# A change to a kernel

A Trainium2 kernel in Tile. Each change is traced through the code before it is run; then its result is given, and at the end why.

## The kernel

This version passes the check below. Parts that the changes do not touch are left out, as marked.

~~~python
from contextlib import ExitStack
import concourse.bass as bass
import concourse.tile as tile
from concourse import mybir
from concourse.bass import ds
from concourse.masks import make_identity
from concourse._compat import with_exitstack
F32 = mybir.dt.float32
I32 = mybir.dt.int32
BF16 = mybir.dt.bfloat16
AF = mybir.ActivationFunctionType
OP = mybir.AluOpType
AX = mybir.AxisListType
ET = mybir.EngineType
NP = 125
P = 128
K = 8
W = 64
D = 64
# ... lines 20 to 26 stand in the diff
SB = 8
SIGMAS = 4.5
LR = 112
RI = 32
EPS = 1e-5
MAGIC = 1597463007.0
@with_exitstack
def gcn_then_mesh_gnn_kernel(ctx: ExitStack, tc: tile.TileContext, a: dict, out: bass.AP):
    nc = tc.nc
    N, F = a["xT"].shape[1], a["xT"].shape[0]
    NB = N // NP
    NT = a["dstT"].shape[1]
    NG = NT // K
    TI, ITS = GI * K, NG // GI
    NACC = N + NR
    CB = 4
    NCH = NB // CB
    CN = CB * NP
    KP = K // 2
    assert N == NB * NP and NB == NCH * CB and NT == ITS * TI
    dram = ctx.enter_context(tc.tile_pool(name="dram", bufs=1, space=bass.MemoryType.DRAM))
    const = ctx.enter_context(tc.tile_pool(name="const", bufs=1))
    NS, NBK = RL // P, -(-N // 256)
    REAL = a["srcR"].shape[1]
    last_group = [min(int((c + 1) * CN * (NR * REAL / N) / (K * P) + 1.6), NG - 1) for c in range(NCH)]
    reach = {}
    for r in range(RI):
        for j in range(NS):
            ends = []
            for at, own, side in ((j * P, r / RI, -1), ((j + 1) * P, (r + 1) / RI, 1)):
                at, other = min(at, REAL), REAL - N / NR
                q = min(at / other if at / other < own else max((at - N / NR) / other, own), 1.0)
                q += side * SIGMAS * (q * (1 - q) / other) ** 0.5
                ends.append(min(max(int(q * N), 0), N - 1) // 256)
            reach[r, j] = ends
    packs, j = [], 0
    while j < NS:
        need = lambda n: max(reach[r, t][1] - reach[r, t][0] + 1 for r in range(RI) for t in range(j, j + n))
        n = max(n for n in range(1, min(5, NS - j) + 1) if n * need(n) * F <= 512)
        packs.append((j, n, need(n)))
        j += n
    half = len(packs) // 2
    packs = sorted(packs[:half], key=lambda p: -p[2]) + sorted(packs[half:], key=lambda p: p[2])
    assert packs[0][2] == packs[-1][2] == max(p[2] for p in packs) <= SB
    blocks_of = [next(sb for j0, n, sb in packs if j0 <= j < j0 + n) for j in range(NS)]
    first_block = {(r, j): min(max((lo + hi + 1 - blocks_of[j]) // 2, 0), NBK - blocks_of[j])
                   for (r, j), (lo, hi) in reach.items()}
    steps = [[next((r for r in range(RI) if first_block[r, j] >= first_block[0, j] + i), RI) for j in range(NS)]
             for i in (1, 2)]
    assert all(first_block[r, j] == first_block[0, j] + sum(r >= s[j] for s in steps) for r, j in reach)
    base_f = dram.tile([NG, 1], F32, name="base_f")
    span_f = dram.tile([NG, 1], F32, name="span_f")
    tab1 = dram.tile([N, F], F32, name="tab1")
    tab2 = dram.tile([N, F], F32, name="tab2")
    rel_d = dram.tile([P, NT], F32, name="rel_d")
    relg_d = dram.tile([NG, 2, KP * P], BF16, name="relg_d")
    mod_d = dram.tile([NR, RL], BF16, name="mod_d")
    rstat_d = dram.tile([NR, 3], F32, name="rstat_d")
    deg_d = dram.tile([4, 2 * NBK * P], F32, name="deg_d")
    dis_d = dram.tile([1, 2 * NBK * P], F32, name="dis_d")
    tabs_p = [dram.tile([N, D], F32, name=f"tab_p{s}") for s in range(2)]
    tabs_q = [dram.tile([N + 1, D], F32, name=f"tab_q{s}") for s in range(2)]
    tabs_q3 = [dram.tile([N + W, 3, D], BF16, name=f"tab_q3{s}") for s in range(2)]
    e1_d = dram.tile([128, NG * KP * P], F32, name="e1_d")
    def bank(name):
        return psum.tile([128, 512], F32, name=f"ps_{name}")
    ident = const.tile([128, 128], F32, name="ident")
    make_identity(nc, ident)
    iow = const.tile([P, W], F32, name="iow")
    nc.gpsimd.iota(iow, pattern=[[1, W]], base=0, channel_multiplier=0,
                   allow_small_or_imprecise_dtypes=True)
    iop = const.tile([128, 1], F32, name="iop")
    for h in range(2):
        nc.gpsimd.iota(iop[h * W:(h + 1) * W, :], pattern=[[0, 1]], base=0, channel_multiplier=1,
# ... lines 101 to 103 left out
    base_row = const.tile([1, NG], I32, name="base_row")
# ... lines 105 to 108 left out
    with tc.tile_pool(name="prep", bufs=2) as prep:
        ldst = prep.tile([P, NT], I32, name="ldst", bufs=1)
        nc.sync.dma_start(ldst, a["dstT"])
        for g0 in range(0, NG, P):
            n = min(P, NG - g0)
# ... lines 114 to 123 left out
            gr = prep.tile([P, 2, KP, P], BF16, name="gr")
# ... lines 125 to 129 left out
        base_bc = prep.tile([P, NG], F32, name="base_bc", bufs=1)
        nc.sync.dma_start(base_bc, base_f.rearrange("g o -> o g").to_broadcast([P, NG]))
        rows = prep.tile([1, 2, NG], F32, name="rows", bufs=1)
# ... lines 133 to 141 left out
        mins = prep.tile([1, NCH, 2], F32, name="mins", bufs=1)
        nc.gpsimd.iota(mins[:, :, 1], pattern=[[CN, NCH]], base=CN, channel_multiplier=0,
                       allow_small_or_imprecise_dtypes=True)
        nc.vector.memset(mins[:, :, 0], float(N))
        for c in range(NCH):
            if last_group[c] < NG - 1:
                nc.vector.tensor_reduce(mins[:, c:c + 1, 0], rows[:, 0, last_group[c] + 1:], axis=AX.X, op=OP.min)
        nc.vector.tensor_tensor(mins[:, :, 0], mins[:, :, 0], mins[:, :, 1], op=OP.is_ge)
        held = prep.tile([1, 1], F32, name="held", bufs=1)
        nc.vector.tensor_reduce(held, mins[:, :, 0], axis=AX.X, op=OP.min)
        nc.vector.tensor_reduce(most, rows[:, 1, :], axis=AX.X, op=OP.max)
        nc.vector.tensor_scalar(tf[:, 0:1], most, float(W), held, op0=OP.is_lt, op1=OP.mult)
# ... lines 154 to 160 left out
        nc.vector.tensor_tensor(rel3, rel3, base_bc[:, :, None].to_broadcast([P, NG, K]), op=OP.subtract)
# ... lines 162 to 174 left out
    with tc.tile_pool(name="sort", bufs=1) as sp, \
# ... lines 176 to 183 left out
        place1 = sp.tile([1, W], BF16, name="place1")
        places = sp.tile([2, W], BF16, name="places")
# ... lines 186 to 214 left out
        def stage(p, c, kin, kout, vin, vout):
# ... lines 216 to 224 left out
            if nb and c == p:
                half = lambda h: lambda t: blocks(t)[:, :, h * p:(h + 1) * p]
                moves.append(exchange(kin, kout, vin, vout, half(0), half(1),
                                      lambda t: part(t, nb * p).rearrange("q (b x) -> q b x", x=p)))
            elif nb:
# ... lines 230 to 234 left out
                moves.append(exchange(kin, kout, vin, vout, half(0), half(1),
                                      lambda t: part(t, nb * n * c).rearrange("q (b m x) -> q b m x", m=n, x=c)))
            if rem:
# ... lines 238 to 243 left out
                if n > 0:
                    half = lambda h: lambda t: t[:, first:tail].rearrange(
                        "q (m h x) -> q m h x", h=2, x=c)[:, :, h, :]
                    moves.append(exchange(kin, kout, vin, vout, half(0), half(1),
                                          lambda t: part(t, n * c).rearrange("q (m x) -> q m x", x=c)))
                if over:
                    moves.append(exchange(kin, kout, vin, vout, lambda t: t[:, tail:tail + over],
# ... lines 251 to 257 left out
        sums, parts, hots = {}, {}, []
        def degrees(i):
            gs = range(i * GD, min((i + 1) * GD, NG))
            rel = placed[i % 2]
            nc.sync.dma_start(rel[0:1, :len(gs), :], relg_d[gs.start:gs.stop].rearrange("(o g) h c -> o g (h c)", o=1))
            for n, g in enumerate(gs):
                if g % DR == 0:
                    ew = sp.tile([P, DR * K], F32, name="dew", bufs=2)
                    nc.sync.dma_start(ew, a["ewT"][:, g * K:(g + DR) * K])
                    wt = sp.tile([P, DR * K, 4], BF16, name="wt", bufs=2)
                    parts3(sp, "dew", ew, [wt[:, :, k] for k in range(3)], nc.gpsimd)
                    nc.gpsimd.memset(wt[:, :, 3:4], 1.0)
                    parts[g // DR] = wt
                off = pp.tile([128, 512], F32, name="ps_st", bufs=2)
                for k in range(K):
                    nc.tensor.matmul(off[:, k * W:(k + 1) * W], rel[:, n, k * P:(k + 1) * P], places,
                                     start=True, stop=True)
                offs = sp.tile([P, K, W], BF16, name="offs", bufs=3)
                nc.scalar.copy(offs, off.rearrange("p (k w) -> p k w", w=W))
                oh = sp.tile([P, K, W], BF16, name="doh", bufs=3)
                nc.gpsimd.tensor_single_scalar(oh, offs, 0.0, op=OP.is_equal)
                hots.append((i, n, g, oh))
                if len(hots) > 1:
                    sum_up(*hots.pop(0))
            if gs.stop == NG:
                sum_up(*hots.pop(0))
        def sum_up(i, n, g, oh):
            if n == 0:
                sums[i] = pp.tile([128, 512], F32, name="ps_sum", bufs=2)
            wt, at = parts[g // DR], g % DR * K
            for k in range(K):
                h, j = divmod(k, KP)
                nc.tensor.matmul(sums[i][0:4, n * W:(n + 1) * W], wt[:, at + 2 * j + h, :], oh[:, k, :],
                                 start=(k == 0), stop=(k == K - 1))
        def add_degrees(i):
            ps = sums.pop(i)
            for n, g in enumerate(range(i * GD, min((i + 1) * GD, NG))):
                at = nc.values_load(base_row[0:1, g:g + 1], engines=[ET.DVE], min_val=0, max_val=N,
                                    skip_runtime_bounds_check_because="a destination is a node's number or N")
                w = deg[:, ds(at, W)]
                nc.vector.tensor_add(w, w, ps[0:4, n * W:(n + 1) * W])
        p, turn, at_stage, parts_of = 1, 0, 0, -(-NG // GD)
        with tc.manual_schedule(engines={ET.PE, ET.DVE, ET.Activation, ET.Pool}):
            nc.gpsimd.memset(deg, 0.0)
            while p < RL:
                c = p
                while c:
# ... lines 305 to 311 left out
        assert at_stage >= parts_of + 2
        nc.sync.dma_start(deg_d, deg[:, :2 * NBK * P])
        k, free = keys[turn], keys[1 - turn]
        tiles = lambda t: t.rearrange("r (j e) -> r j e", e=P)
        nc.vector.tensor_copy(ki, k)
        mod = sp.tile([NR, RL], BF16, name="mod")
        nc.vector.tensor_scalar(kj, ki, 7, 255, op0=OP.arith_shift_right, op1=OP.bitwise_and)
        nc.vector.tensor_copy(mod, kj)
        nc.sync.dma_start(mod_d, mod)
        nc.vector.tensor_single_scalar(kj, ki, 15, op=OP.arith_shift_right)
        nc.vector.tensor_copy(free, kj)
        b0 = sp.tile([NR, NS], F32, name="b0")
        bn = sp.tile([NR, NS], F32, name="bn")
        more = sp.tile([NR, 2, NS], F32, name="more")
        row_i = sp.tile([NR, 1], I32, name="row_i")
        row_f = sp.tile([NR, 1], F32, name="row_f")
        for j in range(NS):
            nc.gpsimd.memset(b0[:, j:j + 1], float(first_block[0, j]))
            nc.gpsimd.memset(bn[:, j:j + 1], float(blocks_of[j]))
            for i in range(2):
                nc.gpsimd.memset(more[:, i, j:j + 1], float(steps[i][j]))
        nc.gpsimd.iota(row_i, pattern=[[0, 1]], base=0, channel_multiplier=1)
        nc.vector.tensor_single_scalar(row_i, row_i, RI - 1, op=OP.bitwise_and)
        nc.vector.tensor_copy(row_f, row_i)
        nc.vector.tensor_scalar(more, more, row_f, None, op0=OP.is_le)
        for i in range(2):
            nc.vector.tensor_add(b0, b0, more[:, i, :])
        nc.vector.tensor_tensor(tiles(free), tiles(free), b0[:, :, None].to_broadcast([NR, NS, P]), op=OP.subtract)
        far_t = sp.tile([NR, NS], F32, name="far_t")
        ends = sp.tile([NR, 2], F32, name="ends")
        nc.vector.tensor_reduce(far_t, tiles(free), axis=AX.X, op=OP.max)
        nc.vector.tensor_sub(far_t, far_t, bn)
        nc.vector.tensor_reduce(ends[:, 0:1], far_t, axis=AX.X, op=OP.max)
        nc.vector.tensor_reduce(ends[:, 1:2], free, axis=AX.X, op=OP.min)
        nc.vector.tensor_scalar(ends[:, 1:2], ends[:, 1:2], -1.0, -1.0, op0=OP.mult, op1=OP.add)
        nc.vector.tensor_reduce(st[:, 2:3], ends, axis=AX.X, op=OP.max)
        nc.vector.tensor_single_scalar(ki, ki, 127, op=OP.bitwise_and)
        nc.vector.tensor_copy(k, ki)
        nc.sync.dma_start(rstat_d, st)
        for t, to in ((free, slot_t), (k, drel_t), (vals[turn], ew_t)):
            for j0 in range(0, NS, 4):
                n = min(4, NS - j0)
                pt = pp.tile([128, 512], F32, name="ps_st", bufs=2)
                for j in range(n):
                    nc.tensor.transpose(pt[:, j * NR:(j + 1) * NR], tiles(t)[:, j0 + j, :], ident)
                nc.scalar.copy(to[:, j0:j0 + n, :], pt[:, :n * NR].rearrange("e (j r) -> e j r", r=NR))
        rstat = sp.tile([1, 3, NR], F32, name="rstat")
        for i in range(3):
            nc.sync.dma_start(rstat[:, i, :], rstat_d[:, i:i + 1].rearrange("r o -> o r"))
        nc.vector.tensor_copy(rbase_row, rstat[:, 0, :])
        far = sp.tile([1, 4], F32, name="far")
        nc.vector.tensor_reduce(far[:, 0:2], rstat[:, 1:3, :], axis=AX.X, op=OP.max)
        nc.vector.tensor_scalar(far[:, 0:1], far[:, 0:1], float(LR), None, op0=OP.is_lt)
        nc.vector.tensor_scalar(far[:, 1:2], far[:, 1:2], -1.0, None, op0=OP.is_le)
        nc.vector.tensor_mul(far[:, 0:1], far[:, 0:1], far[:, 1:2])
        nc.vector.tensor_scalar_mul(far[:, 2:3], far[:, 0:1], float(NR // RI))
        nc.vector.tensor_scalar(far[:, 3:4], far[:, 0:1], float(-ITS), float(ITS), op0=OP.mult, op1=OP.add)
        nc.vector.tensor_copy(trips[:, 2:4], far[:, 2:4])
    psum = ctx.enter_context(tc.tile_pool(name="psum", bufs=2, space=bass.MemoryType.PSUM))
    def pipelined(n, stages, engines=(ET.PE, ET.DVE, ET.Activation)):
        with tc.manual_schedule(engines=set(engines)):
            for at in range(n + len(stages) - 1):
# ... lines 374 to 381 stand in the diff
    def window_sum(oh, offs, g, val, acc, r0, m, later=None):
        ps = bank("seg")
        for k in range(K):
            r = r0
            for v in val(k):
                n = v.shape[1]
                nc.tensor.matmul(ps[r:r + n, :W], v, oh[:, k, :], start=(k == 0), stop=(k == K - 1))
                r += n
        def add():
            at = nc.values_load(offs[0:1, g:g + 1], engines=[ET.DVE], min_val=0, max_val=N,
                                skip_runtime_bounds_check_because="a destination is a node's number or N, and "
                                "the windows behind it are held to N")
            w = acc[r0:r0 + m, ds(at, W)]
            nc.vector.tensor_add(w, w, ps[r0:r0 + m, :W])
        if later is None:
            add()
        else:
            later.append(add)
    def gather(table, idx, to):
        for k in range(K):
            nc.gpsimd.indirect_dma_start(
                out=to[:, k, :], out_offset=None, in_=table,
                in_offset=bass.IndirectOffsetOnAxis(ap=idx[:, k:k + 1], axis=0))
    def trip_count(i, most):
        return nc.values_load(trips[0:1, i:i + 1], min_val=0, max_val=most,
                              skip_runtime_bounds_check_because="all or none")
    def spread_loop(pool, body, acc, r0, m, which=1):
        with tc.For_i(0, trip_count(which, ITS)) as it:
            drl = pool.tile([P, TI], F32, name="drl")
            nc.sync.dma_start(drl, rel_d[:, ds(it * TI, TI)])
            offs = pool.tile([1, GI], I32, name="offs")
            nc.vector.tensor_copy(offs, base_row[0:1, ds(it * GI, GI)])
            def group(g, val):
                window_sum(one_hot(pool, drl, g), offs, g, lambda k: val(g * K + k), acc, r0, m)
            val = body(it, group)
            last = nc.values_load(span_row[0:1, ds(it, 1)], min_val=0, max_val=N + 1,
                                  skip_runtime_bounds_check_because="a difference of nodes' numbers and 1")
            with tc.For_i(W, last, W):
                nc.vector.tensor_scalar_add(drl, drl, float(-W))
                nc.vector.tensor_scalar(offs, offs, float(W), float(N), op0=OP.add, op1=OP.min)
                for g in range(GI):
                    group(g, val)
    def rsqrt(pool, v, shape, name):
        y = pool.tile(shape, F32, name=f"{name}_y")
        t = pool.tile(shape, F32, name=f"{name}_t")
        nc.vector.tensor_single_scalar(t.bitcast(I32), v.bitcast(I32), 1, op=OP.arith_shift_right)
        nc.vector.tensor_scalar(y.bitcast(I32), t.bitcast(I32), -1.0, MAGIC, op0=OP.mult, op1=OP.add)
        for _ in range(3):
            nc.vector.tensor_mul(t, y, y)
# ... lines 431 to 442 stand in the diff
        r = rsqrt(pool, v, [n, m], f"rs{m}")
        for (o, y), k, i in zip(parts, sizes, at):
            o = o.rearrange("p (k f) -> p k f", f=D)
            nc.vector.tensor_tensor(y, o, r[:, i:i + k, None].to_broadcast(list(y.shape)), op=OP.mult)
    def layernorm16(pool, v):
        s = pool.tile([NP, NB], F32, name="ln_s")
        sq = pool.tile([NP, NB, F], F32, name="ln_sq")
        nc.vector.tensor_reduce(s, v, axis=AX.X, op=OP.add)
        nc.vector.tensor_scalar_mul(s, s, 1.0 / F)
        nc.vector.tensor_tensor(v, v, s[:, :, None].to_broadcast([NP, NB, F]), op=OP.subtract)
        nc.vector.tensor_mul(sq, v, v)
        nc.vector.tensor_reduce(s, sq, axis=AX.X, op=OP.add)
        nc.vector.tensor_scalar(s, s, 1.0 / F, EPS, op0=OP.mult, op1=OP.add)
        r = rsqrt(pool, s, [NP, NB], "ln_r")
        nc.vector.tensor_tensor(v, v, r[:, :, None].to_broadcast([NP, NB, F]), op=OP.mult)
    def column(pool, name, *parts):
        n = sum(p.shape[0] for p in parts)
        t = pool.tile([n, 1], F32, name=name)
        r = 0
        for p in parts:
            nc.scalar.dma_start(t[r:r + p.shape[0], :], p.rearrange("(p o) -> p o", o=1))
            r += p.shape[0]
        return t
    with tc.tile_pool(name="gcn", bufs=1) as gp, tc.tile_pool(name="gcnw", bufs=2) as gw:
        agg = gp.tile([F, NACC], F32, name="agg")
        deg = agg[0:2, :]
        t3 = gp.tile([128, 3, 2, NBK * F], BF16, name="t3")
        fold = gp.tile([SB * F, F], F32, name="fold")
        for b in range(SB):
            nc.sync.dma_start(fold[b * F:(b + 1) * F, :], ident[0:F, 0:F])
        iof = gp.tile([128, 2], F32, name="iof")
        nc.gpsimd.iota(iof, pattern=[[128, 2]], base=0, channel_multiplier=1, allow_small_or_imprecise_dtypes=True)
        ior = gp.tile([P, LR], F32, name="ior")
        nc.gpsimd.iota(ior, pattern=[[1, LR]], base=0, channel_multiplier=0, allow_small_or_imprecise_dtypes=True)
        xn = gp.tile([NP, NB, F], F32, name="xn")
        full, wide = N // P, 4 * P
        nwide = -(-N // wide)
        w1t = gp.tile([F, 32], F32, name="w1t")
        w2t = gp.tile([32, F], F32, name="w2t")
        nc.sync.dma_start(xn, a["xN"])
        nc.sync.dma_start(w1t, a["W1T"])
        nc.sync.dma_start(w2t, a["W2T"])
        b1 = column(gp, "b1", a["L0_gnn_b1"])
        b2 = column(gp, "b2", a["L0_gnn_b2"])
        def weights(pool, it, n):
            ew = pool.tile([P, n], F32, name="ew")
            nc.sync.dma_start(ew, a["ewT"][:, ds(it * n, n)])
            return ew
        def weights_and_ones(pool, it, n):
            wt = pool.tile([P, n, 2], F32, name="wt")
            nc.vector.tensor_copy(wt[:, :, 0], weights(pool, it, n))
            nc.vector.memset(wt[:, :, 1:2], 1.0)
            return lambda t: [wt[:, t, :]]
        def weigh(xg, ew, g):
            nc.vector.tensor_mul(xg, xg, ew[:, g * K:(g + 1) * K, None].to_broadcast([P, K, F]))
        def messages(table, fill):
            with tc.tile_pool(name="parts", bufs=1) as tp:
                tf = tp.tile([128, 2 * NBK, F], F32, name="tf")
                fill(tf)
                nc.scalar.dma_start(table[:full * P, :].rearrange("(b p) f -> p b f", p=P), tf[:, :full, :])
# ... lines 503 to 506 left out
            with tc.tile_pool(name="rows", bufs=2) as rw:
                with tc.For_i(0, trip_count(2, NR // RI)) as it:
# ... lines 509 to 511 left out
                    for t, name in ((slot_t, "rslot"), (drel_t, "rdrel"), (ew_t, "rew")):
                        c = rw.tile([P, NS, RI], F32, name=name, bufs=1)
                        nc.vector.tensor_copy(c, t[:, :, ds(it * RI, RI)])
                        mine.append(c)
# ... lines 516 to 520 left out
                    def half_row(r, h):
                        oh = rw.tile([128, 2, RL // 2], BF16, name="roh", bufs=3)
                        for i in range(2):
                            nc.vector.tensor_scalar(oh[:, i, :], loaded[r][:, h * (RL // 2):(h + 1) * (RL // 2)],
                                                    iof[:, i:i + 1], None, op0=OP.is_equal)
                        return oh
                    def begin(r):
# ... lines 528 to 531 left out
                        ohs = [None, None]
                        h = packs[0][0] // (NS // 2)
                        ohs[h] = half_row(r, h)
                        rows[r] = ohs, wm, bank("seg")
                    def select(r, j0, n, sb):
                        ohs, wm, acc = rows[r]
                        pg = bank("h")
                        for j in range(j0, j0 + n):
                            h, at = divmod(j, NS // 2)
                            if ohs[h] is None:
                                ohs[h] = half_row(r, h)
                            b = first_block[r, j] * F
                            for i in range(3):
                                for u in range(2):
                                    nc.tensor.matmul(pg[:, (j - j0) * sb * F:(j - j0 + 1) * sb * F],
                                                     ohs[h][:, u, at * P:(at + 1) * P], t3[:, i, u, b:b + sb * F],
# ... lines 548 to 552 left out
                        nc.vector.tensor_tensor(
                            msg[:, :n * sb * F].rearrange("p (j s f) -> p j s f", s=sb, f=F),
                            pg[:, :n * sb * F].rearrange("p (j s f) -> p j s f", s=sb, f=F),
                            wm[:, j0:j0 + n, :sb, None].to_broadcast([P, n, sb, F]), op=OP.mult)
                        return r, j0, n, sb, ohd, msg
                    def add_up(r, j0, n, sb, ohd, msg):
# ... lines 559 to 563 left out
                        if (j0, n, sb) == packs[-1]:
# ... lines 565 to 567 left out
                            folds.append((r, sl))
# ... lines 569 to 577 left out
                    for r in range(RI):
# ... lines 579 to 581 left out
                        for i, pack in enumerate(packs):
                            sums.append(select(r, *pack))
                            if len(sums) > 1:
                                add_up(*sums.pop(0))
                            if folds and i >= 2:
                                fold_up(*folds.pop(0))
                    add_up(*sums.pop(0))
                    fold_up(*folds.pop(0))
# ... lines 590 to 605 left out
                    si = sw.tile([P, TI], I32, name="si")
# ... lines 607 to 662 left out
        def between(c):
            t = ts.pop(c)
# ... lines 665 to 669 left out
        def again(c):
            h = hs.pop(c)
# ... lines 672 to 674 left out
            nc.vector.tensor_mul(agg[:, at_wide(c)], pz[:F, :n], dis.pop(c))
# ... lines 676 to 699 left out
        pipelined(NCH, [outputs, lambda c: to_blocks(ts.pop(c), c, x1)])
# ... lines 701 to 703 left out
    wp = ctx.enter_context(tc.tile_pool(name="weights", bufs=1))
    zero3 = wp.tile([W, 3, D], BF16, name="zero3")
# ... lines 706 to 712 left out
    work = raws.enter_context(tc.tile_pool(name="raws", bufs=2))
    L = lambda name: a["L1_gnn_" + name]
# ... lines 715 to 725 left out
    def centred(name, w, b, times):
# ... lines 727 to 737 left out
        rb = work.tile([1, D], F32, name="raw_b")
        nc.sync.dma_start(rb, b.rearrange("(o f) -> o f", o=1))
        mb = work.tile([1, 1], F32, name="raw_mb")
        nc.vector.tensor_reduce(mb, rb, axis=AX.X, op=OP.add)
        nc.vector.tensor_scalar_mul(mb, mb, 1.0 / D)
        row = work.tile([1, D], F32, name="raw_c")
        nc.vector.tensor_scalar(row, rb, mb, None, op0=OP.subtract)
# ... lines 745 to 756 left out
    ee1 = centred("ee1", L("edge_enc_w1"), L("edge_enc_b1"), K)
    two = lambda name, v: column(wp, name, v, v)
    e_g = [two("e_g", L("edge_enc_g"))] + [two(f"e_g{s}", L("edge_blk_g")[s]) for s in range(2)]
    e_beta = [two("e_be", L("edge_enc_beta"))] + [two(f"e_be{s}", L("edge_blk_beta")[s]) for s in range(2)]
    sums = [e_beta[0]]
    for s in range(2):
        t = wp.tile([128, 1], F32, name=f"e_bs{s}")
        nc.vector.tensor_add(t, sums[-1], e_beta[s + 1])
        sums.append(t)
    eb_w0, eb_b0, eb1, eb_sr = [], [], [], []
    nb_b0, nb1, nb_w0, nb_s01, nb_cnt, nb_g, nb_beta = [], [], [], [], [], [], []
    g01 = column(wp, "g01", L("edge_enc_g"), L("edge_blk_g")[0])
    for s in range(2):
        w0 = L("edge_blk_w0")[s]
        eb_w0.append(twice(f"eb_w0{s}", w0[0:D, :]))
# ... lines 772 to 775 left out
        eb_b0.append(b0)
        eb1.append(centred(f"eb1{s}", L("edge_blk_w1")[s], L("edge_blk_b1")[s], K))
# ... lines 778 to 780 left out
        eb_sr.append(sr)
# ... lines 782 to 787 left out
        nb_s01.append(wg)
        wn = wp.tile([128, D], F32, name=f"nb_w0{s}")
        nc.sync.dma_start(wn[0:D, :], w0[0:D, :])
        if s:
            nc.vector.tensor_scalar_mul(wn[D:, :], wa[D:, :], e_g[2][D:, :])
        nb_w0.append(wn)
# ... lines 794 to 797 left out
        nb_cnt.append(cr)
        nb_b0.append(column(wp, f"nb_b0{s}", L("node_blk_b0")[s]))
        nb1.append(centred(f"nb1{s}", L("node_blk_w1")[s], L("node_blk_b1")[s], CB))
        nb_g.append(column(wp, f"nb_g{s}", L("node_blk_g")[s]))
        nb_beta.append(column(wp, f"nb_be{s}", L("node_blk_beta")[s]))
# ... lines 803 to 812 left out
    qd = [wp.tile([128, 3, 128], BF16, name=f"qd{i}") for i in range(4)]
    for t in qd:
        nc.gpsimd.memset(t, 0.0)
    raws.close()
    acc = ctx.enter_context(tc.tile_pool(name="acc", bufs=1))
# ... lines 818 to 820 left out
    work = first.enter_context(tc.tile_pool(name="first", bufs=2))
# ... lines 822 to 824 left out
    def node_hidden(products, b0, h, name="seg"):
        ph = bank(name)
        for i, (w, v) in enumerate(products):
            nc.tensor.matmul(ph[:D, :CN], w, v, start=(i == 0), stop=(i == len(products) - 1))
        nc.scalar.activation(h[:, :CN], ph[:D, :CN], AF.Silu, bias=b0)
# ... lines 830 to 841 left out
    def node_mlp(products, b0, w1, b1, update):
        h = work.tile([D, CN], F32, name="nh")
        node_hidden(products, b0, h)
        y = work.tile([NP, CB, D], F32, name="ny")
        normalised(work, NP, (node_second(h, w1, b1), y))
# ... lines 847 to 851 left out
            nc.tensor.matmul(pp[:NP, b * 2 * D:(b + 1) * 2 * D], ns2[:D, at:at + NP], eb_sr[s], start=True, stop=True)
        t = work.tile([NP, CB, 2, D], F32, name="tabs", bufs=bufs)
        nc.scalar.copy(t.rearrange("p b h f -> p (b h f)"), pp[:NP, :])
        t3 = work.tile([NP, CB, 3, D], BF16, name="tabs3", bufs=bufs)
        parts3(work, "tabs3", t[:, :, 1, :], [t3[:, :, i, :] for i in range(3)], eng)
        nc.sync.dma_start(tabs_q3[s][c * CN:(c + 1) * CN].rearrange("(b p) i f -> p b i f", p=NP), t3)
        for h, tab in ((0, tabs_p[s]), (1, tabs_q[s])):
            nc.sync.dma_start(tab[c * CN:(c + 1) * CN, :].rearrange("(b p) f -> p b f", p=NP), t[:, :, h, :])
    def encode():
        xts, hs, ys = {}, {}, {}
        def inputs(c):
            px = bank("t")
            for b in range(CB):
                nc.tensor.transpose(px[:F, b * NP:(b + 1) * NP], x1[:, c * CB + b, :], ident[:NP, :NP])
            xts[c] = work.tile([F, CN], F32, name="xt")
            nc.scalar.copy(xts[c], px[:F, :CN])
        def hidden(c):
            hs[c] = work.tile([D, CN], F32, name="nh")
            node_hidden([(ne_w0, xts.pop(c))], ne_b0, hs[c], "h")
        def outputs(c):
            ys[c] = work.tile([NP, CB, D], F32, name="ny")
            normalised(work, NP, (node_second(hs.pop(c), *ne1), ys[c]))
        def update(c):
            nc.vector.tensor_scalar(ns2[:D, c * CN:(c + 1) * CN], node_turned(ys.pop(c)), ne_g, ne_beta,
                                    op0=OP.mult, op1=OP.add)
        pipelined(NCH, [inputs, hidden, outputs, update, lambda c: send_tables(0, c, nc.gpsimd, 2)])
    def step_products(s, c):
        cs = slice(c * CN, (c + 1) * CN)
        cn = work.tile([1, CN], F32, name="cn", bufs=1)
        nc.sync.dma_start(cn, deg_d[3:4, cs])
        r = 128 if s else D
        return [(nb_w0[s][:r, :], ns2[:r, cs]), (nb_s01[s], s01[:, cs]), (nb_cnt[s], cn)]
    def step_update(s, c, y):
        n = ns2[:D, c * CN:(c + 1) * CN]
        nc.vector.scalar_tensor_tensor(n, y, nb_g[s], n, op0=OP.mult, op1=OP.add)
        nc.vector.tensor_scalar_add(n, n, nb_beta[s])
    def node_step(s, c):
        node_mlp(step_products(s, c), nb_b0[s], *nb1[s], lambda y: step_update(s, c, y))
    def decode_hidden(c):
        ph = bank("seg")
        nc.tensor.matmul(ph[:D, :CN], de_w0, ns2[:D, c * CN:(c + 1) * CN], start=True, stop=True)
        h = work.tile([D, CN], F32, name="dh", bufs=1)
        nc.scalar.activation(h, ph[:D, :CN], AF.Silu, bias=de_b0)
        return h
    def decode_second(c, h):
        po = bank("seg")
        nc.tensor.matmul(po[:NP, :CB * F], ones[:, :NP], de_b1.rearrange("o b f -> o (b f)"), start=True, stop=False)
        for b in range(CB):
            nc.tensor.matmul(po[:NP, b * F:(b + 1) * F], h[:, b * NP:(b + 1) * NP], de_w1,
                             start=False, stop=(b == CB - 1))
        v = x1[:, c * CB:(c + 1) * CB, :]
        nc.vector.tensor_add(v, v, po[:NP, :CB * F].rearrange("p (b f) -> p b f", f=F))
    def decode(c):
        decode_second(c, decode_hidden(c))
    def edge_inputs(col):
        at = work.tile([16, KP * P], F32, name="at")
        nc.sync.dma_start(at, a["attrT"][:, ds(col, KP * P)])
        return at
    def hidden_enc(at):
        ph = bank("h")
        nc.tensor.matmul(ph, ee_w0, at, start=True, stop=True)
# ... lines 913 to 926 stand in the diff
        po = bank("o")
        nc.tensor.matmul(po, ones, b1, start=True, stop=False)
        for j in range(KP):
            nc.tensor.matmul(po[:, j * 128:(j + 1) * 128], h[:, j * P:(j + 1) * P], w1,
                             start=False, stop=(j == KP - 1))
        return po
    def turned(y):
        pt = bank("t")
        for j in range(KP):
# ... lines 936 to 942 stand in the diff
        nh = work.tile([D, CN + P - NP], F32, name="nh", bufs=1)
        nc.vector.memset(nh, 0.0)
# ... lines 945 to 951 stand in the diff
            else:
                es[g] = work.tile([128, KP * P], F32, name="e", bufs=6)
                nc.sync.dma_start(es[g], e1_d[:, col(g)])
        def send_sources(i):
            srcs[i] = work.tile([P, SI * K], I32, name="si")
            nc.sync.dma_start(srcs[i], a["srcT"][:, i * SI * K:(i + 1) * SI * K])
        def send_places(i):
            drls[i] = work.tile([P, DR * K], F32, name="drl")
            nc.sync.dma_start(drls[i], rel_d[:, i * DR * K:(i + 1) * DR * K])
        def ahead(g):
            at = g % SI * K
# ... lines 963 to 969 stand in the diff
                r = slice(h * W, (h + 1) * W)
                if i % 2:
                    eng.dma_start(rb[r, :], relg_d[g:g + 1, h, :].to_broadcast([W, KP * P]))
                else:
                    at = nc.values_load(base_row[0:1, g:g + 1], engines=[eng.engine], min_val=0, max_val=N,
                                        skip_runtime_bounds_check_because="a destination is a node's number or N")
# ... lines 976 to 1032 stand in the diff
                            nc.vector.scalar_tensor_tensor(e, pt, e_g[1], e, op0=OP.mult, op1=OP.add),
# ... lines 1034 to 1059 stand in the diff
            send_places(0)
            for g in range(LA):
                ahead(g)
            with tc.manual_schedule(engines={ET.PE, ET.DVE, ET.Activation}):
                steps()
    def spread_edge_step(s):
        def body(it, group):
            si = work.tile([P, TI], I32, name="si")
            di = work.tile([P, TI], I32, name="di")
            nc.sync.dma_start(si, a["srcT"][:, ds(it * TI, TI)])
            nc.sync.dma_start(di, a["dstT"][:, ds(it * TI, TI)])
            if s == 0:
                ys = work.tile([P, 2, TI, D], F32, name="ys", bufs=1)
                val = lambda t: [ys[:, 0, t, :], ys[:, 1, t, :]]
            else:
                ys = work.tile([P, TI, D], F32, name="ys", bufs=1)
                val = lambda t: [ys[:, t, :]]
            for g in range(GI):
                gs = slice(g * K, (g + 1) * K)
                col = (it * GI + g) * (KP * P)
                pg = work.tile([P, K, D], F32, name="pg")
                qg = work.tile([P, K, D], F32, name="qg")
                gather(tabs_p[s], si[:, gs], pg)
                gather(tabs_q[s], di[:, gs], qg)
                nc.vector.tensor_add(pg, pg, qg)
                e = work.tile([128, KP * P], F32, name="e")
                if s == 0:
                    y0 = ys[:, 0, gs, :]
                    normalised(work, P, (second(hidden_enc(edge_inputs(col)), *ee1), y0))
                    nc.scalar.activation(e, turned(y0), AF.Identity, scale=e_g[0])
                    y = ys[:, 1, gs, :]
                else:
                    nc.sync.dma_start(e, e1_d[:, ds(col, KP * P)])
                    y = ys[:, gs, :]
                normalised(work, P, (second(hidden_blk(s, e, pg), *eb1[s]), y))
                if s == 0:
                    nc.vector.scalar_tensor_tensor(e, turned(y), e_g[1], e, op0=OP.mult, op1=OP.add)
                    nc.sync.dma_start(e1_d[:, ds(col, KP * P)], e)
                group(g, val)
            return val
        spread_loop(work, body, *((s01, 0, 128) if s == 0 else (ns2, D, D)))
    encode()
    first.close()
    for s in range(2):
        with tc.tile_pool(name=f"edges{s}", bufs=2) as work:
            edge_step(s)
        with tc.tile_pool(name=f"spread{s}", bufs=2) as work:
            spread_edge_step(s)
        with tc.tile_pool(name=f"nodes{s}", bufs=2) as work:
            with tc.For_i(0, trip_count(4, 1)):
                for c in range(NCH):
                    node_step(s, c)
                    if s == 0:
                        send_tables(1, c)
                    else:
                        decode(c)
    with tc.tile_pool(name="last", bufs=1) as work:
        layernorm16(work, x1)
        nc.sync.dma_start(out, x1)
def kernel(**inputs):
    import numpy as np
# ... lines 1121 to 1123 left out
    x, src, dst, ew, attr = (ins.pop(k) for k in ("x", "src", "dst", "edge_weight", "edge_attr_8"))
# ... lines 1125 to 1144 left out
    ins["W1T"] = ins.pop("L0_gnn_W1").T
    ins["W2T"] = ins.pop("L0_gnn_W2").T
# ... lines 1147 to 1157 left out
~~~

## The check

Each version is built for the chip and then run in the instruction-level simulator with its race detector on. The run must end, and the outputs must be finite and agree with the reference within bounds. A version can fail by a data race, a semaphore race, a deadlock, NaN or inf, wrong values, a read of memory that it has not written, or a refusal by the build. The simulator fills memory that was never written with NaN and refuses most reads of bytes that still belong to an earlier tile. Tile gives a tile its slot at its first write; tiles of one tag take their slots in the order in which the code first writes them, while other ready work may be reordered; a deadlock over slots is found when the kernel is built.

## Change 1, to the kernel above

~~~diff
--- before.py
+++ after.py
@@ -20,7 +20,6 @@
 GM = 405
 GD = 6
 SI, DR = 81, 45
-R, LA = 5, 3
 GI = 5
 NR = 128
 RL = 3328
@@ -374,8 +373,8 @@
                 for i in reversed(range(len(stages))):
                     if 0 <= at - i < n:
                         stages[i](at - i)
-    def one_hot(pool, drl, g):
-        oh = pool.tile([P, K, W], F32, name="oh")
+    def one_hot(pool, drl, g, bufs=2):
+        oh = pool.tile([P, K, W], F32, name="oh", bufs=bufs)
         nc.vector.tensor_tensor(oh, iow[:, None, :].to_broadcast([P, K, W]),
                                 drl[:, g * K:(g + 1) * K, None].to_broadcast([P, K, W]), op=OP.is_equal)
         return oh
@@ -431,12 +430,12 @@
             nc.vector.scalar_tensor_tensor(t, t, -0.5, v, op0=OP.mult, op1=OP.mult)
             nc.vector.scalar_tensor_tensor(y, t, 1.5, y, op0=OP.add, op1=OP.mult)
         return y
-    def normalised(pool, n, *parts):
+    def normalised(pool, n, *parts, squares=4):
         sizes = [o.shape[1] // D for o, _ in parts]
         m, at = sum(sizes), [sum(sizes[:i]) for i in range(len(sizes))]
         v = pool.tile([n, m], F32, name=f"var{m}")
         for (o, _), k, i in zip(parts, sizes, at):
-            sq = pool.tile([n, k, D], F32, name=f"sq{k}", bufs=4 if k == K else 2)
+            sq = pool.tile([n, k, D], F32, name=f"sq{k}", bufs=squares if k == K else 2)
             nc.scalar.activation(sq, o.rearrange("p (k f) -> p k f", f=D), AF.Square, scale=D ** -0.5)
             nc.vector.tensor_reduce(v[:, i:i + k], sq, axis=AX.X, op=OP.add)
         nc.vector.tensor_scalar_add(v, v, EPS)
@@ -913,14 +912,14 @@
         h = work.tile([128, KP * P], F32, name="h")
         nc.scalar.activation(h, ph, AF.Silu, bias=ee_b0)
         return h
-    def hidden_blk(s, e, pg, more=()):
+    def hidden_blk(s, e, pg, more=(), bufs=2):
         ph = bank("h")
         for i, (w, v) in enumerate([(eb_w0[s], e), *more]):
             nc.tensor.matmul(ph, w, v, start=(i == 0), stop=False)
         for j in range(KP):
             nc.tensor.matmul(ph[:, j * P:(j + 1) * P], pg[:, 2 * j:2 * j + 2, :].rearrange("p k f -> p (k f)"),
                              ident, start=False, stop=(j == KP - 1), is_transpose=True)
-        h = work.tile([128, KP * P], F32, name="h")
+        h = work.tile([128, KP * P], F32, name="h", bufs=bufs)
         nc.scalar.activation(h, ph, AF.Silu, bias=eb_b0[s])
         return h
     def second(h, w1, b1):
@@ -936,7 +935,12 @@
             nc.tensor.transpose(pt[:, j * P:(j + 1) * P], y[:, 2 * j:2 * j + 2, :].rearrange("p k f -> p (k f)"), ident)
         return pt
     def edge_step(s):
+        S = s + 1
+        R, LA = (5, 3) if s == 0 else (6, 4)
         ring = [work.tile([P, K, D], F32, name=f"pg{i}", bufs=1) for i in range(R)]
+        qds = qd + [work.tile([128, 3, 128], BF16, name=f"qe{i}", bufs=1) for i in range(2 * s)]
+        for q in qds[len(qd):]:
+            nc.gpsimd.memset(q, 0.0)
         acc = (s01, 0, 128) if s == 0 else (ns2, D, D)
         ENC, ENC2, TURN, BLK, BLK2, SUM = (0, 1, 2, 3, 4, 5) if s == 0 else (None, None, None, 0, 1, 2)
         CHUNK = 4
@@ -945,7 +949,9 @@
         feats, hids, hidb, y0, y1, es, windows, hots, ohs, srcs, drls, ny, dh = ({} for _ in range(13))
         col = lambda g: slice(g * KP * P, (g + 1) * KP * P)
         real = lambda g: 0 <= g < NG
-        chunk_at = {last_group[c] + SUM + 1: c for c in range(NCH)}
+        of_step = lambda t: [g for g in range(t * S, (t + 1) * S) if real(g)]
+        chunk_at = {last_group[c] // S + SUM + 1: c for c in range(NCH)}
+        assert len(chunk_at) == NCH
         def send(g):
             if s == 0:
                 feats[g] = edge_inputs(g * KP * P)
@@ -963,7 +969,7 @@
             gather(tabs_p[s], srcs[g // SI][:, at:at + K], ring[g % R])
         def send_window(g, eng=nc.sync, parts=range(4)):
             if 0 in parts:
-                windows[g] = qd[g % len(qd)], work.tile([128, KP * P], BF16, name="rb", bufs=3)
+                windows[g] = qds[g % len(qds)], work.tile([128, KP * P], BF16, name="rb", bufs=3 if s == 0 else 5)
             q, rb = windows[g]
             for i in parts:
                 h = i // 2
@@ -976,57 +982,60 @@
                     eng.dma_start(q[r, :, h * D:(h + 1) * D], tabs_q3[s][ds(at, W)])
         def hot(g):
             q, rb = windows.pop(g)
-            ot = work.tile([128, KP * P], BF16, name="ot")
+            ot = work.tile([128, KP * P], BF16, name="ot", bufs=2 * S)
             nc.vector.tensor_scalar(ot, rb, iop, None, op0=OP.is_equal)
             hots[g] = [(q[:, i, :], ot) for i in range(3)]
         def steps():
-            for g in range(2):
-                send(g)
-                send_window(g)
-            hot(0)
+            for t in range(2):
+                for g in of_step(t):
+                    send(g)
+                    send_window(g)
+            for g in of_step(0):
+                hot(g)
             later = []
-            for g in range(NG + SUM + 1 + CHUNK):
-                if real(g + 2):
-                    send(g + 2)
-                if g + 8 - SUM >= 0 and real(g + 8 - SUM) and (g + 8 - SUM) % DR == 0:
-                    send_places((g + 8 - SUM) // DR)
-                if real(g - BLK + LA) and g >= BLK:
-                    if (g - BLK + LA + 8) % SI == 0 and real(g - BLK + LA + 8):
-                        send_sources((g - BLK + LA + 8) // SI)
-                    ahead(g - BLK + LA)
+            for t in range(-(-NG // S) + SUM + 1 + CHUNK):
+                for g in of_step(t + 2):
+                    send(g)
+                for g in range(t * S, (t + 1) * S):
+                    if g + 8 - SUM * S >= 0 and real(g + 8 - SUM * S) and (g + 8 - SUM * S) % DR == 0:
+                        send_places((g + 8 - SUM * S) // DR)
+                    n = g - BLK * S + LA
+                    if real(n) and g >= BLK * S:
+                        if (n + 8) % SI == 0 and real(n + 8):
+                            send_sources((n + 8) // SI)
+                        ahead(n)
                 def window_part(i):
-                    if real(g - BLK + 2) and g - BLK >= 0:
-                        send_window(g - BLK + 2, nc.scalar, [i])
+                    if t >= BLK:
+                        for g in of_step(t - BLK + 2):
+                            send_window(g, nc.scalar, [i])
                 while later:
                     later.pop(0)()
-                if real(g - SUM + 1):
-                    c = g - SUM + 1
-                    ohs[c] = one_hot(work, drls[c // DR], c % DR)
-                if real(g - BLK + 1) and g - BLK >= 0:
-                    hot(g - BLK + 1)
+                for c in of_step(t - SUM + 1):
+                    ohs[c] = one_hot(work, drls[c // DR], c % DR, 2 * S)
+                if t >= BLK:
+                    for c in of_step(t - BLK + 1):
+                        hot(c)
                 parts = []
-                if s == 0 and real(g - ENC2):
-                    c = g - ENC2
-                    y0[c] = work.tile([P, K, D], F32, name="y0", bufs=5)
-                    parts.append((second(hids.pop(c), *ee1), y0[c]))
-                if real(g - BLK2):
-                    c = g - BLK2
-                    y1[c] = work.tile([P, K, D], F32, name="y")
+                if s == 0:
+                    for c in of_step(t - ENC2):
+                        y0[c] = work.tile([P, K, D], F32, name="y0", bufs=5)
+                        parts.append((second(hids.pop(c), *ee1), y0[c]))
+                for c in of_step(t - BLK2):
+                    y1[c] = work.tile([P, K, D], F32, name="y", bufs=2 * S)
                     parts.append((second(hidb.pop(c), *eb1[s]), y1[c]))
-                if g - 1 in chunk_at:
-                    c = chunk_at[g - 1]
+                if t - 1 in chunk_at:
+                    c = chunk_at[t - 1]
                     ny[c] = work.tile([P, CB, D], F32, name="ny", bufs=1)
                     parts.append((node_second(nh, *nb1[s], n=P, name="seg"), ny[c]))
                 if parts:
-                    normalised(work, P, *parts)
+                    normalised(work, P, *parts, squares=4 - s)
                 window_part(0)
-                if s == 0 and real(g - TURN):
-                    c = g - TURN
-                    es[c] = work.tile([128, KP * P], F32, name="e", bufs=6)
-                    nc.scalar.activation(es[c], turned(y0[c]), AF.Identity, scale=e_g[0])
+                if s == 0:
+                    for c in of_step(t - TURN):
+                        es[c] = work.tile([128, KP * P], F32, name="e", bufs=6)
+                        nc.scalar.activation(es[c], turned(y0[c]), AF.Identity, scale=e_g[0])
                 window_part(1)
-                if real(g - SUM):
-                    c = g - SUM
+                for c in of_step(t - SUM):
                     y, e = [y1.pop(c)], es.pop(c)
                     if s == 0:
                         later.append(lambda c=c, e=e, pt=turned(y[0]): (
@@ -1034,26 +1043,26 @@
                             nc.sync.dma_start(e1_d[:, col(c)], e)))
                         y.insert(0, y0.pop(c))
                     window_sum(ohs.pop(c), base_row, c, lambda k: [v[:, k, :] for v in y], *acc, later)
-                if s == 0 and real(g):
-                    hids[g] = hidden_enc(feats.pop(g))
+                if s == 0:
+                    for c in of_step(t):
+                        hids[c] = hidden_enc(feats.pop(c))
                 window_part(2)
-                if real(g - BLK):
-                    c = g - BLK
-                    hidb[c] = hidden_blk(s, es[c], ring[c % R], hots.pop(c))
+                for c in of_step(t - BLK):
+                    hidb[c] = hidden_blk(s, es[c], ring[c % R], hots.pop(c), 2 * S)
                 window_part(3)
-                if g in chunk_at:
-                    node_hidden(step_products(s, chunk_at[g]), nb_b0[s], nh)
-                if g - 2 in chunk_at:
-                    c = chunk_at[g - 2]
+                if t in chunk_at:
+                    node_hidden(step_products(s, chunk_at[t]), nb_b0[s], nh)
+                if t - 2 in chunk_at:
+                    c = chunk_at[t - 2]
                     step_update(s, c, node_turned(ny.pop(c)))
-                if g - 3 in chunk_at:
-                    c = chunk_at[g - 3]
+                if t - 3 in chunk_at:
+                    c = chunk_at[t - 3]
                     if s == 0:
                         send_tables(1, c)
                     else:
                         dh[c] = decode_hidden(c)
-                if s and g - 4 in chunk_at:
-                    c = chunk_at[g - 4]
+                if s and t - 4 in chunk_at:
+                    c = chunk_at[t - 4]
                     decode_second(c, dh.pop(c))
         with tc.For_i(0, trip_count(0, 1)):
             send_sources(0)
~~~

### Trace

1. Hunks in order.
 - `R, LA = 5, 3` leaves module level.
 - `one_hot` gains `bufs` (tag `oh`).
 - `normalised` gains `squares` (tag `sq8`).
 - `hidden_blk` gains `bufs` (tag `h`).
 - `edge_step` gains `S = s + 1`, its own `R, LA`, two extra `qe` tiles for s=1, `of_step`, and a `chunk_at` keyed by step.
 - `send_window` indexes `qds`, with `rb` at 3 or 5 slots; `ot` gets `2 * S`.
 - `steps()` walks steps of S groups: sends, places, gathers, windows, one-hots, `parts`, window sums (PSUM tag `ps_seg`), hidden layers (`ps_h`), and chunk work (`ps_seg` among others).

2. Does s=0 change? There S=1, R=5, LA=3, `qds` equals `qd`, `rb` has 3 slots, `ot`, `oh`, `h` and `y` have 2, and `squares` is 4. `of_step(t)` is `[t]` or empty, and `n = g - BLK * S + LA` with `g >= BLK * S` is the old condition. Nothing moves, so only s=1 (BLK=0, BLK2=1, SUM=2, S=2) needs tracing.

3. Is an odd NG handled? DR=45 and SI=81 must divide NG, because whole slices are taken, so NG is a multiple of 405 and may be odd. With NG=405, `of_step(202)` is `[404]` alone through `real(g)`. The loop has 203+2+1+4 = 210 trips. The latest chunk step is at most 404//2+3 = 205, and its `t - 4` work lands at 209, the last trip. Closed.

4. Is the gather ring overwritten early? Before the loop `ahead(0..3)` fills slots 0 to 3. Step 0 gathers 4 and 5; step t gathers 2t+4 and 2t+5. Slot (2t+4)%6 last held group 2t-2, which `hidden_blk(s, es[c], ring[c % R], ...)` read in step t-1. Live groups 2t to 2t+5 are six distinct residues. Closed by `R, LA = ... (6, 4)`.

5. Do `srcs` and `drls` arrive in time? `(n + 8) % SI == 0` is met at n=73, which sends table 1, first used at n=81. The third table, sent at n=154, takes the slot whose last reader was n=80. For places, g+4=45 at g=41 (t=20), first used by group 45, whose one-hot is made at t=23. Both tags have 2 slots from the pool, and each reused slot's readers come earlier. Closed.

6. Windows: q and `rb`. Step t's `window_part(0)` and `(2)` write q for groups 2t+4 and 2t+5. Groups 2t and 2t+1 are still to be read by `hidden_blk`, so six q tiles are live, and `qds` has four plus two. The `memset(q, 0.0)` fills the off-diagonal blocks of the new ones. The fifth and sixth `rb` tiles come at step 0; the sixth takes the slot of group 0, read by the prologue's `hot`. Closed.

7. SBUF rings. `e`: step t sends 2t+4 and 2t+5; in s=1 the last read is in `hidden_blk` at its own step, so six are live against `bufs=6`. `oh`: two made while two wait for `window_sum`, four slots. `ot`: likewise four. `y`: two written while the previous two wait for `window_sum`, four slots. `h`: two read by `second` before the next two are written, four slots. `sq8` is freed by its own reduce. The per-partition total cannot be formed, since many `wp` and `acc` tiles are left out.

8. PSUM tag `ps_o`: two `second` calls per step fill the pool's two slots. Both are released by the final `tensor_tensor` of the same `normalised`. Tag `ps_h`: two `hidden_blk` calls, each released by its Silu. Closed.

9. PSUM tag `ps_seg`, with two slots from `tile_pool(name="psum", bufs=2, ...)`, `bank` passing no `bufs`. In step t `window_sum(..., *acc, later)` is called for both groups of `of_step(t - SUM)`. Each takes `ps = bank("seg")`, and its `add` is put on `later`, which runs only at the next step's `while later: later.pop(0)()`. So both slots stay held from mid-step t to the start of step t+1. Before the change one slot was held, leaving one free.

10. Does anything else want `ps_seg` in that interval? Yes: `node_hidden(step_products(s, chunk_at[t]), nb_b0[s], nh)` uses its default `name="seg"`. An example, with `last_group[0]` taken as 21: chunk step 10+3 = 13, and `of_step(11)` is groups 22 and 23, both real. Generally a chunk step sums the two groups of the step after the one holding `last_group[c]`, so early chunks meet two held slots. `node_hidden`'s first matmul writes a third `ps_seg` tile and must wait until group 22's add has read its bank.

11. Can that add go first? DVE's work after step 13's window sums needs no later PE result: chunks are many steps apart, so no `step_update` intervenes. DVE reaches `later` in step 14, and the slot wait alone would resolve. The question is what the add itself waits for.

12. In s=1 `acc` is `(ns2, D, D)`, and the add does `w = acc[r0:r0 + m, ds(at, W)]`, `tensor_add(w, w, ...)`: a write to `ns2` partitions 64 to 127 at a runtime column with `min_val=0, max_val=N`. The matmul of `node_hidden` reads `ns2[:r, cs]` with r=128, from `return [(nb_w0[s][:r, :], ns2[:r, cs]), ...]`. That read precedes the add in code order. The add's possible range covers `cs`, so the write after read must be ordered: the add waits for the matmul.

13. The cycle: the matmul waits for a `ps_seg` slot; the slot is released by group 22's add (or, for the second slot, group 23's); each add waits for the matmul's read of `ns2`. `manual_schedule` over PE, DVE and Activation keeps the code order, and tiles of one tag are first written in code order, so the third tile cannot be skipped. Could the read come from another copy of `ns2`? No, both name the same persistent tile.

14. Was this absent before? With one group per step there was one held slot and one free slot for `node_hidden`; its Silu released it with no add involved. s=0 still has that shape. Nothing in the diff gives `ps_seg` a third slot or moves the adds in front of `node_hidden`.

15. Remaining uses. `decode_hidden` at `t - 3` also takes `ps_seg` as a third tile, but it reads `ns2[:D, ...]`, partitions 0 to 63, which the adds do not write; it merely waits for the next step's add. `decode_second` reads `dh` and writes `x1`, so the same holds. `node_second(..., name="seg")` comes after the adds and before the new sums, so it has a slot.

16. Forecast. The slot counts of the SBUF rings close; the unformed SBUF total is a lesser uncertainty. The `ps_seg` cycle of step 13 lies on every schedule that keeps code order, and is met at the first chunk step of `edge_step(1)` that sums two groups. Slot cycles are found when the kernel is built, so the expected failure is a deadlock.

Verdict before the run: it deadlocks (chance of passing: 5 in 100).

### Result

The version deadlocked.

~~~text
DeadlockException: Deadlock detected!
Tile cn_89144 (needed by I-89145, InstDMACopy from kernel.py::880) is waiting for a slot of tag 'cn' (without tag= or offset=, a tile's tag is its name) of pool 'edges1' (bufs=1); all of that tag's slots are held by cn_87772.
Tile drl_93101 (needed by I-93102, InstDMACopy from kernel.py::966) is waiting for a slot of tag 'drl' (without tag= or offset=, a tile's tag is its name) of pool 'edges1' (bufs=2); all of that tag's slots are held by drl_85713, drl_89179.
Tile si_98593 (needed by I-98594, InstDMACopy from kernel.py::963) is waiting for a slot of tag 'si' (without tag= or offset=, a tile's tag is its name) of pool 'edges1' (bufs=2); all of that tag's slots are held by si_85711, si_91584.
Tile e_87957 (needed by I-87958, InstDMACopy from kernel.py::960) is waiting for a slot of tag 'e' (without tag= or offset=, a tile's tag is its name) of pool 'edges1' (bufs=6); all of that tag's slots are held by e_87438, e_87440, e_87605, e_87607, e_87779, e_87781.
Tile ps_seg_87774 (needed by I-87775, InstMatmult from kernel.py::827) is waiting for a slot of tag 'ps_seg' (without tag= or offset=, a tile's tag is its name) of pool 'psum' (bufs=2); all of that tag's slots are held by ps_seg_87722, ps_seg_87731.
If the tiles on a line above must be live at the same time, raise bufs= for their tag or give some of them another tag.
  line 1163, in kernel: with tile.TileContext(nc) as tc:
~~~

## Trying a fix

Step 13 found it: ps_seg_87774 at line 827 is `node_hidden`'s tile; ps_seg_87722 and ps_seg_87731 are the window sums. Step 15 misses `decode_second`, whose DVE add precedes `later` and would lock likewise. One shared bank per step mends both.

~~~diff
--- before.py
+++ after.py
@@ -379,11 +379,12 @@
                                 drl[:, g * K:(g + 1) * K, None].to_broadcast([P, K, W]), op=OP.is_equal)
         return oh
-    def window_sum(oh, offs, g, val, acc, r0, m, later=None):
-        ps = bank("seg")
+    def window_sum(oh, offs, g, val, acc, r0, m, later=None, ps=None, x=0):
+        if ps is None:
+            ps = bank("seg")
         for k in range(K):
             r = r0
             for v in val(k):
                 n = v.shape[1]
-                nc.tensor.matmul(ps[r:r + n, :W], v, oh[:, k, :], start=(k == 0), stop=(k == K - 1))
+                nc.tensor.matmul(ps[r:r + n, x:x + W], v, oh[:, k, :], start=(k == 0), stop=(k == K - 1))
                 r += n
         def add():
@@ -392,5 +393,5 @@
                                 "the windows behind it are held to N")
             w = acc[r0:r0 + m, ds(at, W)]
-            nc.vector.tensor_add(w, w, ps[r0:r0 + m, :W])
+            nc.vector.tensor_add(w, w, ps[r0:r0 + m, x:x + W])
         if later is None:
             add()
@@ -1036,4 +1037,5 @@
                         nc.scalar.activation(es[c], turned(y0[c]), AF.Identity, scale=e_g[0])
                 window_part(1)
+                ps = bank("seg") if of_step(t - SUM) else None
                 for c in of_step(t - SUM):
                     y, e = [y1.pop(c)], es.pop(c)
@@ -1043,5 +1045,6 @@
                             nc.sync.dma_start(e1_d[:, col(c)], e)))
                         y.insert(0, y0.pop(c))
-                    window_sum(ohs.pop(c), base_row, c, lambda k: [v[:, k, :] for v in y], *acc, later)
+                    window_sum(ohs.pop(c), base_row, c, lambda k: [v[:, k, :] for v in y], *acc, later,
+                               ps, c % S * W)
                 if s == 0:
                     for c in of_step(t):
~~~

Each step of `edge_step(1)` again holds one `ps_seg` slot until its adds, leaving one for `node_hidden` and `decode_second`. The two sums use disjoint columns; the first is complete before the second's `start` clears only bits, as `sum_up` already relies on. The waits on `cn`, `drl`, `si` and `e` should follow from the stalled matmul. Left-out bank names, the SBUF total and a race hidden by the deadlock remain the risks. Chance of passing: 83 in 100.

The patched version passed the check.

The run confirms that the build now orders `edge_step(1)` and that its outputs pass; the patched version was not run on a chip. The patch cures the fault: both sums share one bank, in columns 0 to 127, and no add moves. It gives up separate banks, so the slot is free only after both adds. The lock in `decode_second` was never met by itself. No other printed place needs mending.

## Why change 1 failed

The deciding rule is that, where all of a tag's slots are held, the release of at least one of them must not depend on the instruction that waits for a slot. Here both releases did depend on it, through the write after read on `ns2`, which the messages do not name.

For `decode_second` the rule is the same, but the dependence runs through DVE's own order instead of through `ns2`. Before the change, one group per step left a free slot for both.

On a chip. The build stops while the instructions are being ordered, so no program exists and nothing reaches a chip.

On a chip. The build stops while the instructions are being ordered, so no program exists and nothing reaches a chip.

The trace in hindsight. The forecast was right. Steps 9 to 13 decided it and hold.

Step 15 is false on `decode_second`: "so the same holds". Its matmul into `po` would wait for an add, and that add waits on DVE behind `nc.vector.tensor_add(v, v, po...)`. No run showed this second cycle alone; the shared bank leaves it a free slot too.

Step 11's "chunks are many steps apart" rests on sizes not printed; the assert on `chunk_at` shows only that the steps differ. The SBUF total left open in step 7 is closed by the pass of the patched version, whose SBUF tiles are those of the change.

To carry over. When a pipeline step is widened to several groups, count for each tag the slots whose releasing instruction comes later in the code, and for each user of that tag that finds no free slot check whether all of those releases must follow it, for example through shared data or through the kept order of the releasing engine or of the user's own engine.
